# A change to a kernel

A Trainium2 kernel in Tile. Each change is traced through the code before it is run; then its result is given, and at the end why.

## The inputs

From the reference program:

~~~python
kernel_name = 'mk_macaron_d2_jaxref_r8_e0b0c8'
~~~

The reference program's inputs, by name, type and shape:

~~~text
L0_attn_x: float32 [4, 512, 128]
L0_attn_wq: float32 [128, 128]
L0_attn_wk: float32 [128, 128]
L0_attn_wv: float32 [128, 128]
L0_attn_out_w: float32 [128, 128]
L0_attn_out_b: float32 [128]
L0_ffn_q_node_w: float32 [15, 128]
L0_ffn_q_node_b: float32 [15]
L0_ffn_q_w1: float32 [16, 128, 64]
L0_ffn_q_b1: float32 [16, 64]
L0_ffn_q_w2: float32 [16, 64, 128]
L0_ffn_q_b2: float32 [16, 128]
L0_ffn_k_node_w: float32 [15, 128]
L0_ffn_k_node_b: float32 [15]
L0_ffn_k_w1: float32 [16, 128, 64]
L0_ffn_k_b1: float32 [16, 64]
L0_ffn_k_w2: float32 [16, 64, 128]
L0_ffn_k_b2: float32 [16, 128]
L0_ffn_v_node_w: float32 [15, 128]
L0_ffn_v_node_b: float32 [15]
L0_ffn_v_w1: float32 [16, 128, 64]
L0_ffn_v_b1: float32 [16, 64]
L0_ffn_v_w2: float32 [16, 64, 128]
L0_ffn_v_b2: float32 [16, 128]
L1_attn_norm_w: float32 [128]
L1_attn_W_in: float32 [128, 512]
L1_attn_conv_w: float32 [256, 4]
L1_attn_conv_b: float32 [256]
L1_attn_W_x: float32 [256, 96]
L1_attn_W_dt: float32 [64, 256]
L1_attn_b_dt: float32 [256]
L1_attn_A_log: float32 [256, 16]
L1_attn_D: float32 [256]
L1_attn_W_out: float32 [256, 128]
L1_ffn_gate_w: float32 [8, 128]
L1_ffn_gate_bias: float32 [8]
L1_ffn_w1: float32 [8, 256, 128]
L1_ffn_w2: float32 [8, 128, 256]
L1_ffn_w3: float32 [8, 256, 128]
L1_ffn_sw1: float32 [256, 128]
L1_ffn_sw2: float32 [128, 256]
L1_ffn_sw3: float32 [256, 128]
~~~

## The kernel

This version passes the check below.

~~~python
from contextlib import ExitStack
from functools import partial
from itertools import cycle
import ml_dtypes
import numpy as np
import concourse.bacc as bacc
import concourse.bass as bass
import concourse.tile as tile
from concourse import mybir
from concourse._compat import with_exitstack
from concourse.bass import ts
from concourse.bass_utils import run_bass_kernel_spmd
F32 = mybir.dt.float32
F32R = mybir.dt.float32r
BF16 = mybir.dt.bfloat16
U8 = mybir.dt.uint8
I32 = mybir.dt.int32
AF = mybir.ActivationFunctionType
ALU = mybir.AluOpType
AX = mybir.AxisListType
P = 128
B, S, D = 4, 512, 128
NT = S // P
EPS = 1e-5
LEAVES, LEAF_W, DEPTH = 16, 64, 4
NODES = LEAVES - 1
NCH = LEAVES * LEAF_W // P
TREES = 3
ALL_LEAVES = TREES * LEAVES
CONST_ROW = TREES * NODES
LEAF_LO = 64
H_LAG, T_ATTEND = 1.5, 30.0
STATE_AT = 9, 28
def _order():
    tree, expert, mixed_tree, mixed_expert = 41.0, 40.0, 74.6, 64.7
    first, head, state = 82.0, 88.0, 86.0
    order = []
    clock = 0.0
    def go(kind, b, span):
        nonlocal clock
        order.append((kind, b, clock, span))
        clock += span
    go("tree1", 0, tree)
    go("tree1", 1, tree)
    order.append(("split", 0, clock, 60.0))
    for b in range(2, B):
        go("tree1", b, mixed_tree)
    for b in range(B):
        order.append(("head", b, first + head * b, head))
    for b in range(B - 1):
        go("tree2", b, mixed_tree)
    go("expert1", 0, expert)
    go("tree2", B - 1, tree)
    begin = clock
    for b in range(1, B):
        go("expert1", b, mixed_expert)
    for b in range(B):
        order.append(("state", b, begin + state * b + STATE_AT[bool(b)], state))
    for b in range(B - 1):
        go("expert2", b, mixed_expert)
    go("expert2", B - 1, expert)
    return order
HEADS, HD = 16, 8
HALF = HEADS // 2
V_COLS = (HEADS - 1) * (HD + 1) + 32
FAR = 2.0**100
R_BIAS, R_HH, R_LH, R_HL, R_MAX = 0, 24, 56, 88, 120
EXPERTS, INTER = 8, 256
NST, RANK = 16, 64
DIN = 256
SCRATCH = 1024
KEPT = 2688
AHEAD = 3
LAG, LAG_MIX, LAG_EXPERT, LAG_STATE = 3, 3, 2, 5
CH = P // NST
ORDER = _order()
BUFS = {
    **dict(ring=8, stage=3, b1=1, b2=1, ln=2, xh=3, xl=3),
    **dict(bits=1, taken=2, mask=2, sel=1, full=3, hh=4, hl=4, tree_q=2, tree_k=2),
    **dict(vf=1, v=1, p=3, pT=3),
    **dict(q_bias=4, k_bias=2, bias=2, vv=1, rot=2, head_q=2, head_k=2, km=6, mh=1, ml=1),
    **dict(pt=6, mixed=2, o=2, oT=1),
    **dict(moe_w=2, lgT=1, u0=3, u1=3, y=2),
    **dict(hid=1, xs=2, sz=2, conv=1, xd=1, bcs=2, dt=1, dtx=1, pos=2, decay=3, states=6),
}
@with_exitstack
def macaron(ctx: ExitStack, tc: tile.TileContext, t: dict, stages: int = 6):
    nc = tc.nc
    const = ctx.enter_context(tc.tile_pool(name="const", bufs=1))
    wp = ctx.enter_context(tc.tile_pool(name="work", bufs=1))
    psum = ctx.enter_context(tc.tile_pool(name="psum", bufs=None, space=bass.MemoryType.PSUM))
    def bank(tag, bufs):
        return lambda: psum.tile([P, S], F32, tag=tag, name=tag)
    mm_tile, sp_tile, tr_tile = bank("mm", 2), bank("sp", 3), bank("tr", 1)
    ac_tile, ah_tile = bank("ac", 1), bank("ah", 1)
    hm_tile, st_tile = bank("hm", 1), bank("st", 1)
    scratch = const.tile([P, SCRATCH], F32, tag="scratch", name="scratch")
    turns, taken_of = {}, [0]
    def tiny(shape, tag, bufs=2):
        n = int(np.prod(shape[1:]))
        if tag not in turns:
            first = taken_of[0]
            taken_of[0] += bufs * n
            assert taken_of[0] <= SCRATCH
            turns[tag] = cycle([scratch[:, first + n * i : first + n * i + n] for i in range(bufs)])
        out = next(turns[tag])
        if len(shape) == 2:
            return out
        names = "abcd"[: len(shape) - 1]
        sizes = dict(zip(names, shape[1:]))
        return out.rearrange(f"p ({' '.join(names)}) -> p {' '.join(names)}", **sizes)
    def work(role, shape=(S,), dtype=F32):
        return wp.tile([P, *shape], dtype, tag=role, name=role, bufs=BUFS[role])
    def load(name, engine, dtype=F32):
        src = t[name]
        dst = const.tile(list(src.shape), dtype, tag=f"c_{name}", name=f"c_{name}")
        engine.dma_start(out=dst, in_=src)
        return dst
    def move(out, in_):
        nc.sync.dma_start(out=out.bitcast(F32), in_=in_.bitcast(F32))
    def flat(a):
        return a if len(a.shape) == 2 else a.rearrange("p a b -> p (a b)")
    def split(hi, lo, src, by=None):
        nc.scalar.copy(hi, src)
        (by or nc.gpsimd).tensor_sub(lo, src, hi)
    def load_split(name, src, shape, alloc_hi, alloc_lo, engine, by=None):
        raw = work("stage", shape)
        engine.dma_start(out=raw, in_=src)
        split(alloc_hi, alloc_lo, raw, by)
        return raw
    def mm3(ps, lhs, rhs, start=True, stop=True):
        (lh, ll), (rh, rl) = lhs, rhs
        nc.tensor.matmul(ps, lhsT=lh, rhs=rl, start=start, stop=False)
        nc.tensor.matmul(ps, lhsT=ll, rhs=rh, start=False, stop=False)
        nc.tensor.matmul(ps, lhsT=lh, rhs=rh, start=False, stop=stop)
    kept = const.tile([P, KEPT], F32, tag="kept", name="kept")
    cut = 0
    def keep(n):
        nonlocal cut
        cut += n
        assert cut <= KEPT
        return kept[:, cut - n : cut]
    rows = keep(B * S).rearrange("p (b n d) -> p b n d", b=B, n=NT)
    x = [rows[:, b] for b in range(B)]
    nc.sync.dma_start(out=x[0], in_=t["x"][0].rearrange("(n p) d -> p n d", p=P))
    small = keep(t["small"].shape[1])
    nc.sync.dma_start(out=small, in_=t["small"])
    rounded = const.tile([P, (2 + TREES) * D + 2 * EXPERTS], F32R, tag="rounded", name="rounded")
    nodes = rounded[:, :D], rounded[:, D : 2 * D]
    fb2 = rounded[:, 2 * D : (2 + TREES) * D].rearrange("p (k d) -> p k d", k=TREES)
    gate_w = rounded[:, -2 * EXPERTS : -EXPERTS], rounded[:, -EXPERTS:]
    load_split("nodes", t["nodes"], [P], *nodes, nc.scalar)
    whole = keep(2 * P).bitcast(BF16).rearrange("p (k d) -> p k d", k=4)
    nc.scalar.dma_start(out=whole, in_=t["whole"])
    leafpath, ident_h, future, future_t = (whole[:, k, :] for k in range(4))
    at = {}
    col = 0
    for name, n in SMALL:
        at[name] = small[:, col : col + n]
        col += n
    ident = at["ident"]
    def split_tree(k):
        by = nc.vector if k == 0 else None
        w = []
        for m, (n, shape) in enumerate((("fff_w1", [NCH * P]), ("fff_w2", [NCH, D]))):
            hi, lo = work("ring", shape, F32R), work("ring", shape, F32R)
            raw = load_split(n, t[f"{n}_{k}"], shape, hi, lo, nc.sync, by)
            for part, src in enumerate((hi, lo)):
                move(t["tree_parts"][:, k, 2 * m + part, :], flat(src))
            w.append((hi, lo))
        return w, raw
    def second_bias(k, raw):
        b1, b2 = work("b1", [NCH, P]), work("b2", [D])
        nc.sync.dma_start(out=b1, in_=t["fff_b1"][:, k * NCH : (k + 1) * NCH, :])
        nc.sync.dma_start(out=b2, in_=t["fff_b2"][:, k, :])
        ps = tr_tile()[:, :D]
        for c in range(NCH):
            nc.tensor.matmul(
                ps, lhsT=b1[:, c, :], rhs=raw[:, c, :], start=(c == 0), stop=(c == NCH - 1)
            )
        nc.vector.tensor_add(b2, b2, ps)
        nc.scalar.copy(fb2[:, k, :], b2)
        nc.vector.tensor_sub(fb2[LEAF_LO:, k, :], b2[LEAF_LO:], fb2[LEAF_LO:, k, :])
    tree_parts = [split_tree(0)]
    for b in range(1, B):
        nc.sync.dma_start(out=x[b], in_=t["x"][b].rearrange("(n p) d -> p n d", p=P))
    rope = aw = out_w = out_b = None
    lower = w_in = w_x = w_dt = w_out = gather = bc = None
    def late_loads():
        nonlocal rope, aw, out_w, out_b
        table = const.tile([P, 2 * S + 2 * D], F32, tag="table", name="table")
        rope = table[:, : 2 * S].rearrange("p (k s) -> p k s", k=2)
        nc.sync.dma_start(out=rope, in_=t["rope"])
        both = const.tile([P, 5, 2, D], F32R, tag="weights", name="attn_w")
        aw = [(both[:, k, 0, :], both[:, k, 1, :]) for k in range(5)]
        for k, (hi, lo) in enumerate(aw):
            load_split("attn_w", t[f"attn_w{k}"], [D], hi, lo, nc.sync)
        out_w, out_b = table[:, 2 * S : 2 * S + D], table[:, 2 * S + D :]
        nc.sync.dma_start(out=table[:, 2 * S :], in_=t["out_wb"])
        yield
    neg_b1 = keep(TREES * NCH)
    nc.vector.tensor_scalar_mul(neg_b1, at["fff_b1"], -1.0)
    def inverse_root(out, in_, eps):
        shape = list(out.shape)
        v, y, s = tiny(shape, "ir_v"), tiny(shape, "ir_y"), tiny(shape, "ir_s")
        nc.vector.tensor_scalar_add(v, in_, eps)
        nc.vector.tensor_scalar(
            y.bitcast(I32), v.bitcast(I32), -0.5, float(0x5F3759DF), ALU.mult, ALU.add
        )
        for k in range(3):
            nc.vector.tensor_mul(s, y, y)
            nc.vector.scalar_tensor_tensor(s, s, -0.5, v, ALU.mult, ALU.mult)
            nc.vector.scalar_tensor_tensor(out if k == 2 else y, s, 1.5, y, ALU.add, ALU.mult)
    def stats(b):
        st = tiny([P, NT, 6], "bn")
        mv = tiny([P, NT, 2], "mv")
        for i in range(NT):
            nc.vector.bn_stats(st[:, i, :], x[b][:, i, :])
        for i in range(NT):
            nc.vector.bn_aggr(mv[:, i, :], st[:, i, :])
        rstd, shift = tiny([P, NT], "rstd"), tiny([P, NT], "shift")
        inverse_root(rstd, mv[:, :, 1], EPS)
        nc.vector.scalar_tensor_tensor(shift, mv[:, :, 0], -1.0, rstd, ALU.mult, ALU.mult)
        return mv[:, :, 1], rstd, shift
    def layer_norm(b, rstd, shift, on_act=False):
        ln = work("ln")
        for i in range(NT):
            out, by, to = ln[:, ts(i, P)], rstd[:, i : i + 1], shift[:, i : i + 1]
            if on_act:
                nc.scalar.activation(out, x[b][:, i, :], AF.Identity, scale=by, bias=to)
            else:
                nc.gpsimd.tensor_scalar(out, x[b][:, i, :], by, to, ALU.mult, ALU.add)
        return ln
    def transposed(src, bank):
        ps = bank()
        for i in range(NT):
            nc.tensor.transpose(ps[:, ts(i, P)], src[:, ts(i, P)], ident)
        return ps
    def features(src, scale=None):
        ps = transposed(src, tr_tile)
        hi, lo = work("xh", dtype=F32R), work("xl", dtype=F32R)
        if scale is None:
            nc.scalar.copy(hi, ps)
            nc.vector.tensor_sub(lo, ps, hi)
        else:
            nc.scalar.mul(hi, ps, scale)
            nc.vector.scalar_tensor_tensor(lo, ps, scale, hi, ALU.mult, ALU.subtract)
        return hi, lo
    def fetch_tree(k):
        w = []
        for m in range(4):
            w.append(work("ring", [NCH * P], F32R))
            move(w[m], t["tree_parts"][:, k, m, :])
        w2 = [m.rearrange("p (c d) -> p c d", c=NCH) for m in w[2:]]
        return tuple(w[:2]), tuple(w2)
    def tree_prep(b, st):
        _, rstd, shift = stats(b)
        ln = layer_norm(b, rstd, shift, st.call == 0)
        yield
        st.xn = xn = features(ln)
        yield
        ps = tr_tile()
        mm3(ps, nodes, xn)
        bits = work("bits", dtype=BF16)
        nc.vector.tensor_scalar(bits, ps, at["node_b"], 0.0, ALU.add, ALU.is_ge)
        yield
        ps = tr_tile()
        nc.tensor.matmul(ps, lhsT=leafpath, rhs=bits, start=True, stop=True)
        taken = work("taken", dtype=U8)[:ALL_LEAVES]
        nc.vector.tensor_scalar(taken, ps[:ALL_LEAVES], 0.0, None, ALU.is_equal)
        rows = t["fff_taken"][st.call]
        nc.sync.dma_start(out=rows, in_=taken)
        st.masks = []
        for k in range(TREES):
            mask = work("mask", (NCH, S), U8)
            pairs = rows[k * LEAVES : (k + 1) * LEAVES].rearrange("(c l) s -> l c s", l=2)
            for m in range(2):
                nc.sync.dma_start(
                    out=mask[m * LEAF_W : (m + 1) * LEAF_W],
                    in_=pairs[m : m + 1].to_broadcast([LEAF_W, NCH, S]),
                )
            st.masks.append(mask)
        st.sel = work("sel", dtype=F32R)
        nc.vector.tensor_scalar(st.sel, ps, 0.0, None, ALU.is_equal)
    def tree_main(b, st):
        xn = st.xn
        weights = [fetch_tree(0) if st.call else tree_parts[0][0]]
        pairs = work("tree_q", (2, S), F32R), work("tree_k", (2, S), F32R)
        st.qk = [(m[:, 0, :], m[:, 1, :]) for m in pairs]
        accs = {}
        if not st.call:
            second_bias(0, tree_parts[0][1])
        def first(n):
            k, c = divmod(n, NCH)
            if c == 0:
                if k + 1 < TREES:
                    if st.call:
                        weights.append(fetch_tree(k + 1))
                    else:
                        tree_parts.append(split_tree(k + 1))
                        weights.append(tree_parts[k + 1][0])
            if c == 4 and k and not st.call:
                second_bias(k, tree_parts[k][1])
            ps = mm_tile()
            mm3(ps, [m[:, ts(c, P)] for m in weights[k][0]], xn)
            full, h = work("full"), (work("hh", dtype=F32R), work("hl", dtype=F32R))
            nc.vector.scalar_tensor_tensor(
                full, ps, neg_b1[:, n : n + 1], st.masks[k][:, c, :], ALU.max, ALU.mult
            )
            nc.scalar.copy(h[0], full)
            (nc.vector if n % 3 == 0 else nc.gpsimd).tensor_sub(h[1], full, h[0])
            return h
        def second(n, h):
            k, c = divmod(n, NCH)
            if c == 0:
                accs[k] = ac_tile()
            acc = accs[k]
            mm3(acc, [m[:, c, :] for m in weights[k][1]], h, start=(c == 0), stop=False)
            if c < NCH - 1:
                return
            nc.tensor.matmul(acc, lhsT=fb2[:, k, :], rhs=st.sel, start=False, stop=True)
            if k < 2:
                q = st.qk[k]
                scale = D**-0.5 if k == 0 else 1.0
                nc.scalar.mul(q[0], acc, scale)
                nc.vector.scalar_tensor_tensor(q[1], acc, scale, q[0], ALU.mult, ALU.subtract)
            else:
                st.vf = work("vf")
                nc.scalar.copy(st.vf, acc)
        later = Later(LAG)
        for n in range(TREES * NCH):
            h = first(n)
            later.step()
            later.add(partial(second, n, h))
            yield
        while later.queue:
            later.step()
            if later.queue:
                yield
    def tree_attention(b, st):
        v = work("v")
        nc.vector.tensor_copy(v, transposed(st.vf, tr_tile))
        yield
        den, nmx = tiny([P, NT], "den"), tiny([P, NT], "nmx")
        probs = {}
        def score(i):
            ps = sp_tile()
            mm3(ps, [m[:, ts(i, P)] for m in st.qk[0]], st.qk[1])
            nc.vector.tensor_reduce(nmx[:, i : i + 1], ps, AX.X, ALU.max, negate=True)
            probs[i] = work("p")
            nc.scalar.activation(
                probs[i], ps, AF.Exp, bias=nmx[:, i : i + 1], accum_out=den[:, i : i + 1]
            )
        def turn(i):
            ps = transposed(probs[i], sp_tile)
            probs[i] = work("pT")
            (nc.vector.tensor_copy if i % 2 else nc.scalar.copy)(probs[i], ps)
        def mix(i):
            out = sp_tile()[:, :D]
            for j in range(NT):
                nc.tensor.matmul(
                    out,
                    lhsT=probs[i][:, ts(j, P)],
                    rhs=v[:, ts(j, P)],
                    start=(j == 0),
                    stop=(j == NT - 1),
                )
            half = tiny([P, 1], "half")
            nc.vector.reciprocal(half, den[:, i : i + 1])
            nc.vector.tensor_scalar_mul(half, half, 0.5)
            nc.vector.scalar_tensor_tensor(
                x[b][:, i, :], out, half, x[b][:, i, :], ALU.mult, ALU.add
            )
        for step in range(NT + 2):
            for lag, f in enumerate((score, turn, mix)):
                if 0 <= step - lag < NT:
                    f(step - lag)
                    if step < NT + 1:
                        yield
    def head_consts():
        qs, ks = [], []
        for n, lst, name in ((4, qs, "q_bias"), (2, ks, "k_bias")):
            for u in range(n):
                stack = work(name, (2, S), F32R)
                nc.gpsimd.memset(stack.bitcast(F32), 1.0)
                for g in range(2):
                    raw = work("bias")
                    nc.sync.dma_start(out=raw[:R_HH], in_=t[name][u % 2, g])
                    nc.scalar.copy(stack[:R_HH, g, :], raw[:R_HH])
                lst.append(stack)
        vv = work("vv", (2, NT, V_COLS))
        nc.gpsimd.memset(vv, 0.0)
        by_head = vv[:, :, :, : HEADS * (HD + 1)].rearrange("p m n (h c) -> p m n h c", h=HEADS)
        for m in range(2):
            nc.gpsimd.memset(by_head[:, m, :, :, HD:], 1.0)
        return qs, ks, (vv, by_head)
    def drop_future(ps, mask):
        n = ps.shape[1]
        nc.tensor.matmul(
            ps,
            lhsT=ident_h,
            rhs=mask.unsqueeze(1).to_broadcast([P, n, P]),
            start=False,
            stop=True,
        )
    def head_prep(b, st, consts):
        all_qs, _, (_, by_head) = consts()
        st.qs = all_qs[b % 2 * 2 : b % 2 * 2 + 2]
        _, rstd, shift = stats(b)
        ln = layer_norm(b, rstd, shift)
        nc.gpsimd.tensor_add(x[b], x[b], out_b.unsqueeze(1).to_broadcast([P, NT, D]))
        yield
        xn = features(ln)
        yield
        parts = work("head_q", (2, S), F32R), work("head_k", (2, S), F32R)
        for k in range(2):
            r = [work("rot"), work("rot")]
            for m in range(2):
                ps = tr_tile()
                mm3(ps, aw[2 * k + m], xn)
                nc.vector.tensor_mul(r[m], ps, rope[:, m, :])
                yield
            nc.gpsimd.tensor_add(r[0], r[0], r[1])
            scale = HD**-0.5 if k == 0 else 1.0
            hi, lo = parts[k][:, 0, :], parts[k][:, 1, :]
            nc.scalar.mul(hi, r[0], scale)
            nc.vector.scalar_tensor_tensor(lo, r[0], scale, hi, ALU.mult, ALU.subtract)
        ps = tr_tile()
        for i in range(NT):
            mm3(ps[:, ts(i, P)], [m[:, ts(i, P)] for m in xn], aw[4])
        nc.scalar.copy(
            by_head[:, b % 2, :, :, :HD], ps.rearrange("p (n h d) -> p n h d", n=NT, h=HEADS)
        )
        st.parts = [m[:, k, :] for m in parts for k in range(2)]
        yield
    def head_stack(b, st, consts, u):
        ks = consts()[1]
        qh, ql, kh, kl = st.parts
        half = slice(u * 64, u * 64 + 64)
        for row, q, k in ((R_HH, qh, kh), (R_LH, ql, kh), (R_HL, qh, kl)):
            move(ks[u][row : row + 32], k[half])
            move(st.qs[u][row : row + 32], q[half])
        yield
    def head_keys(b, st, consts, u, g):
        ks = consts()[1]
        km = st.km[u, g] = [work("km", (2, S), F32R) for _ in range(2)]
        for j in range(4):
            nc.gpsimd.tensor_scalar(
                km[j // 2][:, j % 2, :], ks[u][:, g, :], at["head"][:, j : j + 1], 0.0, ALU.mult, ALU.add
            )
        yield
    def head_scores(b, st, u, g):
        qs, km = st.qs[u], st.km[u, g]
        nmx = st.nmx[u, g] = tiny([P, NT, 4], "hmax", 3)
        for i in range(NT):
            kw = (i + 1) * P
            each = (4, 2, 1, 1)[i]
            for j0 in range(0, 4, each):
                if i + j0:
                    yield
                view = hm_tile()[:, : each * kw].rearrange("p (h k) -> p h k", h=each)
                for n in range(each):
                    nc.tensor.matmul(
                        view[:, n, :],
                        lhsT=qs[:R_MAX, g, ts(i, P)],
                        rhs=km[(j0 + n) // 2][:R_MAX, (j0 + n) % 2, :kw],
                        start=(n == 0),
                        stop=False,
                    )
                drop_future(view[:, :, i * P :], future)
                nc.vector.tensor_reduce(nmx[:, i, j0 : j0 + each], view, AX.X, ALU.max, negate=True)
    def head_maxima(b, st, u, g):
        ps = sp_tile()
        for i in range(NT):
            nc.tensor.transpose(ps[:4, ts(i, P)], st.nmx[u, g][:, i, :], ident)
        hi, lo = work("mh", dtype=F32R), work("ml", dtype=F32R)
        nc.scalar.copy(hi[:4], ps[:4])
        nc.vector.tensor_sub(lo[:4], ps[:4], hi[:4])
        move(st.qs[u][R_MAX : R_MAX + 4, g, :], hi[:4])
        move(st.qs[u][R_MAX + 4 :, g, :], lo[:4])
        yield
    mix_later = Later(LAG_MIX)
    def head_mix(b, st, consts, u, g):
        vv = consts()[2][0]
        km, qs = st.km[u, g], st.qs[u]
        if (u, g) == (0, 0):
            st.o = work("o")
        acc = ah_tile()
        def mix(kt, prob):
            for j in range(4):
                h = u * HALF + 2 * j + g
                nc.tensor.matmul(
                    acc[32 * j : 32 * j + 32, kt * P :],
                    lhsT=vv[:, b % 2, kt, h * (HD + 1) : h * (HD + 1) + 32],
                    rhs=prob[j],
                    start=(kt == 0),
                    stop=(kt == NT - 1),
                )
        mixed = []
        def take():
            mixed.append(work("mixed"))
            nc.scalar.copy(mixed[0], acc)
        def turn():
            ps = transposed(mixed[0], sp_tile).rearrange("p (n j c) -> p n j c", n=NT, j=4)
            rden = tiny([P, NT, 4], "rden")
            nc.vector.reciprocal(rden, ps[:, :, :, HD])
            view = st.o.rearrange("p (n u j g d) -> p n u j g d", n=NT, u=2, j=4, g=2)
            nc.vector.tensor_mul(
                view[:, :, u, :, g, :],
                ps[:, :, :, :HD],
                rden.unsqueeze(3).to_broadcast([P, NT, 4, HD]),
            )
        for kt in range(NT):
            n = S - kt * P
            prob = []
            each = (1, 1, 2, 4)[kt]
            for j0 in range(0, 4, each):
                view = sp_tile()[:, : each * n].rearrange("p (h k) -> p h k", h=each)
                for j in range(each):
                    nc.tensor.matmul(
                        view[:, j, :],
                        lhsT=km[(j0 + j) // 2][:, (j0 + j) % 2, ts(kt, P)],
                        rhs=qs[:, g, kt * P :],
                        start=(j == 0),
                        stop=False,
                    )
                drop_future(view[:, :, :P], future_t)
                pt = work("pt")[:, : each * n].rearrange("p (h k) -> p h k", h=each)
                nc.scalar.activation(pt, view, AF.Exp)
                prob += [pt[:, j, :] for j in range(each)]
                mix_later.step()
                if j0 + each == 4:
                    mix_later.add(partial(mix, kt, prob))
                    if kt == NT - 1:
                        mix_later.add(take)
                        mix_later.add(turn, 1)
                if (kt, j0) != (NT - 1, 0):
                    yield
    def head_end(b, st):
        mix_later.flush()
        yield
        oT = work("oT")
        nc.scalar.copy(oT, transposed(st.o, tr_tile))
        yield
        ps = tr_tile()
        for i in range(NT):
            nc.tensor.matmul(ps[:, ts(i, P)], lhsT=oT[:, ts(i, P)], rhs=out_w, start=True, stop=True)
        nc.vector.tensor_add(flat(x[b]), flat(x[b]), ps)
    def split_experts():
        nonlocal lower
        load_split("gate_w", t["gate_w"], [EXPERTS], *gate_w, nc.sync)
        lower = keep(EXPERTS * EXPERTS).rearrange("p (a b) -> p a b", a=EXPERTS)
        nc.sync.dma_start(out=lower, in_=t["lower"])
        for e in range(EXPERTS + 1):
            w = work("moe_w", (2, 2 * INTER), F32R)
            load_split("moe", t["moe_w13"][:, e, :], [2 * INTER], w[:, 0, :], w[:, 1, :], nc.sync)
            move(t["moe_parts"][:, e], w)
            yield
    def fetch_expert(e):
        w2 = None
        if e % 4 == 0:
            n = min(8, 2 * (EXPERTS + 1 - e))
            w2 = work("ring", [8, D], F32)
            nc.sync.dma_start(out=w2[:, :n], in_=t["moe_w2"][:, 2 * e : 2 * e + n, :])
        w = work("ring", [2, 2 * INTER], F32R)
        move(w, t["moe_parts"][:, e])
        return w, w2
    def expert_prep(b, st):
        _, rstd, shift = stats(b)
        ln = layer_norm(b, rstd, shift, True)
        yield
        st.xn = xn = features(ln)
        yield
        E = EXPERTS
        ps = tr_tile()
        mm3(ps[:E], gate_w, xn)
        lgT = work("lgT")
        nc.scalar.copy(lgT[:E], ps[:E])
        yield
        ps = tr_tile()
        for i in range(NT):
            nc.tensor.transpose(ps[:, ts(i, E)], lgT[:E, ts(i, P)], ident[:E, :E])
        lg = ps[:, : NT * E].rearrange("p (n e) -> p n e", e=E)
        def g(name, shape):
            return tiny([P, *shape], f"g_{name}", 1)
        top, tot = g("top", [NT]), g("tot", [NT])
        ex, sc, bi, rank = (g(n, [NT, E]) for n in ("ex", "sc", "bi", "rank"))
        st.comb = tiny([P, NT, E], "comb")
        gt, eq = g("gt", [NT, E, E]), g("eq", [NT, E, E])
        def over(a):
            return a.unsqueeze(2).to_broadcast([P, NT, E])
        nc.vector.tensor_reduce(top, lg, AX.X, ALU.max)
        nc.vector.tensor_sub(ex, lg, over(top))
        nc.scalar.activation(ex, ex, AF.Exp)
        nc.vector.tensor_reduce(tot, ex, AX.X, ALU.add)
        nc.vector.reciprocal(tot, tot)
        nc.vector.tensor_mul(sc, ex, over(tot))
        nc.vector.tensor_add(bi, sc, at["gate_b"].unsqueeze(1).to_broadcast([P, NT, E]))
        other = bi.unsqueeze(2).to_broadcast([P, NT, E, E])
        own = bi.unsqueeze(3).to_broadcast([P, NT, E, E])
        nc.vector.tensor_tensor(gt, other, own, ALU.is_gt)
        nc.vector.tensor_tensor(eq, other, own, ALU.is_equal)
        nc.vector.tensor_mul(eq, eq, lower.unsqueeze(1).to_broadcast([P, NT, E, E]))
        nc.vector.tensor_add(gt, gt, eq)
        nc.vector.tensor_reduce(rank, gt, AX.X, ALU.add)
        nc.vector.tensor_scalar(rank, rank, 1.5, 0.25, ALU.is_lt, ALU.mult)
        nc.vector.tensor_mul(st.comb, rank, sc)
        yield
    def expert_main(b, st, last):
        xn = st.xn
        weights = [fetch_expert(e) for e in range(AHEAD)]
        def first(e, c):
            w13 = [weights[e][0][:, k, :] for k in range(2)]
            ps1, ps3 = mm_tile(), sp_tile()
            mm3(ps1, [m[:, ts(c, P)] for m in w13], xn)
            mm3(ps3, [m[:, ts(2 + c, P)] for m in w13], xn)
            u = work(f"u{c}")
            nc.scalar.activation(u, ps1, AF.Tanh, scale=0.5)
            nc.vector.scalar_tensor_tensor(u, u, 1.0, ps1, ALU.add, ALU.mult)
            nc.vector.tensor_mul(u, u, ps3)
            return u
        def second(e, h):
            w2 = weights[e - e % 4][1]
            acc = ac_tile()
            for i in range(NT):
                for c in range(2):
                    nc.tensor.matmul(
                        acc[:, ts(i, P)],
                        lhsT=h[c][:, ts(i, P)],
                        rhs=w2[:, e % 4 * 2 + c, :],
                        start=(c == 0),
                        stop=(c == 1),
                    )
            if e < EXPERTS:
                y = work("y")
                for i in range(NT):
                    nc.scalar.mul(y[:, ts(i, P)], acc[:, ts(i, P)], st.comb[:, i, e : e + 1])
                nc.gpsimd.tensor_add(flat(x[b]), flat(x[b]), y)
            else:
                nc.vector.scalar_tensor_tensor(
                    flat(x[b]), acc, 0.25, flat(x[b]), ALU.mult, ALU.add
                )
        later = Later(LAG_EXPERT)
        for e in range(EXPERTS + 1):
            if e + AHEAD < EXPERTS + 1:
                weights.append(fetch_expert(e + AHEAD))
            h = []
            for c in range(2):
                h.append(first(e, c))
                later.step()
                yield
            later.add(partial(second, e, h))
        while later.queue:
            later.step()
            if later.queue:
                yield
        if last:
            store(b)
    def state_consts():
        nonlocal w_in, w_x, w_dt, w_out, gather, bc
        all_w = load("state_w", nc.sync)
        w_x, w_out, bc = (all_w[:, k : k + 2, :] for k in (0, 2, 4))
        w_dt = flat(all_w[:, 6:8, :])
        gather = all_w[:, 8, :].rearrange("p (a k) -> p a k", a=4)
        both = const.tile([P, 2, 2 * DIN], F32R, tag="weights", name="w_in")
        w_in = both[:, 0, :], both[:, 1, :]
        load_split("w_in", t["w_in"], [2 * DIN], *w_in, nc.sync)
        A = keep(2 * NST)
        nc.scalar.activation(A, at["A_log"], AF.Exp)
        nc.vector.tensor_scalar_mul(A, A, -1.0)
        taps = keep(10)
        nc.vector.tensor_scalar_mul(taps, at["conv"], 0.5)
        nc.vector.tensor_scalar_mul(w_out, w_out, 0.5)
        return A, taps
    def state_prep(b, st, consts):
        _, taps = consts()
        var, rstd, shift = stats(b)
        rms = tiny([P, NT], "rms")
        nc.vector.tensor_mul(rms, rstd, rstd)
        nc.vector.tensor_mul(rms, rms, var)
        inverse_root(rms, rms, EPS)
        ln = layer_norm(b, rstd, shift, True)
        nc.gpsimd.tensor_add(flat(x[b]), flat(x[b]), ln)
        hid = work("hid")
        for i in range(NT):
            nc.gpsimd.tensor_scalar(
                hid[:, ts(i, P)], ln[:, ts(i, P)], rms[:, i : i + 1], 0.0, ALU.mult, ALU.add
            )
        yield
        xn = features(hid, at["norm_w"])
        yield
        xs, sz = work("xs", (2, S)), work("sz", (2, S))
        st.xs, st.sz = xs, sz
        for c in range(2):
            ps = st_tile()
            mm3(ps, [m[:, ts(c, P)] for m in w_in], xn)
            tap = taps[:, c * 4 : c * 4 + 4]
            cv = work("conv")
            nc.vector.tensor_scalar(cv, ps, tap[:, 3:4], taps[:, 8 + c : 9 + c], ALU.mult, ALU.add)
            for k in range(1, 4):
                nc.vector.scalar_tensor_tensor(
                    cv[:, k:], ps[:, : S - k], tap[:, 3 - k : 4 - k], cv[:, k:], ALU.mult, ALU.add
                )
            nc.scalar.activation(xs[:, c, :], cv, AF.Tanh)
            nc.vector.scalar_tensor_tensor(xs[:, c, :], xs[:, c, :], 1.0, cv, ALU.add, ALU.mult)
            yield
        for c in range(2):
            ps = st_tile()
            mm3(ps, [m[:, ts(2 + c, P)] for m in w_in], xn)
            nc.scalar.activation(sz[:, c, :], ps, AF.Tanh, scale=0.5)
            nc.vector.scalar_tensor_tensor(sz[:, c, :], sz[:, c, :], 1.0, ps, ALU.add, ALU.mult)
            yield
        ps = st_tile()
        for c in range(2):
            nc.tensor.matmul(ps, lhsT=w_x[:, c, :], rhs=xs[:, c, :], start=(c == 0), stop=(c == 1))
        xd = work("xd")
        nc.scalar.copy(xd, ps)
        yield
        st.bcs = bcs = work("bcs", (2, S))
        for k in range(2):
            ps = st_tile()
            nc.tensor.matmul(ps, lhsT=bc[:, k, :], rhs=xd, start=True, stop=True)
            nc.scalar.copy(bcs[:, k, :], ps)
            yield
        u, e = work("dt", (2, S)), work("dtx", (2, S))
        pos = []
        for c in range(2):
            ps = st_tile()
            nc.tensor.matmul(ps, lhsT=w_dt[:, ts(c, P)], rhs=xd, start=True, stop=True)
            b_dt = at["b_dt"][:, c : c + 1]
            nc.scalar.activation(e[:, c, :], ps, AF.Abs, bias=b_dt)
            pos.append(work("pos"))
            nc.vector.tensor_scalar(pos[c], ps, b_dt, 0.0, ALU.add, ALU.max)
            yield
        nc.scalar.activation(e, e, AF.Exp, scale=-1.0)
        nc.vector.tensor_scalar_add(u, e, 1.0)
        nc.vector.scalar_tensor_tensor(e, u, 1.0, e, ALU.subtract, ALU.subtract)
        nc.scalar.activation(u, u, AF.Ln)
        for c in range(2):
            nc.gpsimd.tensor_sub(pos[c], pos[c], e[:, c, :])
            nc.vector.tensor_add(u[:, c, :], u[:, c, :], pos[c])
        dt, dtx = u, e
        nc.gpsimd.tensor_mul(dtx, dt, xs)
        yield
        for m, src in enumerate((dt, dtx)):
            for c in range(2):
                nc.sync.dma_start(
                    out=t["state_rows"][b, m, c].rearrange("r g s -> g r s"),
                    in_=src[:, c, :],
                )
        yield
    def spread(out, rows):
        src = rows.unsqueeze(1).to_broadcast([CH, NST, *rows.shape[1:]])
        nc.sync.dma_start(out=out, in_=src)
    def state_main(b, st, consts):
        A = consts()[0]
        xs, sz, bcs = st.xs, st.sz, st.bcs
        accs = {}
        def sums(c, a, hs):
            if a == 0:
                accs[c] = ah_tile()
            for g in range(4):
                nc.tensor.matmul(
                    accs[c][32 * g : 32 * g + 32, :],
                    lhsT=gather[:, a, :],
                    rhs=hs[g],
                    start=(a == 0),
                    stop=(a == 3),
                )
        def close(c):
            nc.vector.scalar_tensor_tensor(
                xs[:, c, :], xs[:, c, :], at["D"][:, c : c + 1], accs[c], ALU.mult, ALU.add
            )
            nc.gpsimd.tensor_mul(xs[:, c, :], xs[:, c, :], sz[:, c, :])
        later = Later(LAG_STATE)
        for c in range(2):
            for a in range(4):
                hs = []
                rows = t["state_rows"][b, :, c, CH * a : CH * a + CH]
                for g in range(4):
                    k = c * NST + 4 * g + a
                    if g % 2 == 0:
                        decay, states = work("decay", (2, S)), work("states", (2, S))
                        spread(decay, rows[0, :, g : g + 2, :])
                        spread(states, rows[1, :, g : g + 2, :])
                    dA, h = decay[:, g % 2, :], states[:, g % 2, :]
                    hs.append(h)
                    nc.scalar.activation(dA, dA, AF.Exp, scale=A[:, k : k + 1])
                    nc.vector.tensor_mul(h, h, bcs[:, 0, :])
                    nc.vector.tensor_tensor_scan(h, dA, h, 0.0, ALU.mult, ALU.add)
                    nc.gpsimd.tensor_mul(h, h, bcs[:, 1, :])
                    later.step()
                    yield
                later.add(partial(sums, c, a, hs))
                if a == 3:
                    later.add(partial(close, c))
        while later.queue:
            later.step()
            yield
        ps = tr_tile()
        for i in range(NT):
            for c in range(2):
                nc.tensor.matmul(
                    ps[:, ts(i, P)],
                    lhsT=xs[:, c, ts(i, P)],
                    rhs=w_out[:, c, :],
                    start=(c == 0),
                    stop=(c == 1),
                )
        nc.vector.tensor_add(flat(x[b]), flat(x[b]), ps)
    def store(b):
        nc.sync.dma_start(out=t["out"][b].rearrange("(n p) d -> p n d", p=P), in_=x[b])
    jobs = []
    calls = iter(range(2 * B))
    def job(start, end, steps, gen, *after):
        jobs.append(Job(start, end, steps, gen, after))
        return jobs[-1]
    def once(f):
        made = []
        def get():
            if not made:
                made.append(f())
            return made[0]
        return get
    def early(f):
        f()
        yield
    heads, states = once(head_consts), once(state_consts)
    done = [None] * B
    def needs(*a):
        return [j for j in a if j is not None]
    def add_tree(b, start, span):
        st = State()
        st.call = next(calls)
        p = job(start - 15, start - 4, 4, tree_prep(b, st), *needs(done[b]))
        m = job(start, start + span, TREES * NCH + LAG, tree_main(b, st), p)
        start += span + 1
        done[b] = job(start, start + T_ATTEND, 3 * NT, tree_attention(b, st), m)
    keys, mixes = [], []
    def add_head(b, start, span):
        st = State()
        st.km, st.nmx = {}, {}
        quad = span / 4
        p = job(start - 32, start - 12, 6, head_prep(b, st, heads), *needs(done[b]))
        for q in range(4):
            u, g = q // 2, q % 2
            s0 = start + quad * q
            if g == 0:
                p = job(
                    s0 - 11, s0 - 10, 1, head_stack(b, st, heads, u), p, *keys[-3:-2], *mixes[-6:-5]
                )
            keys.append(job(s0 - 6, s0 - 5, 1, head_keys(b, st, heads, u, g), p))
            a = job(s0, s0 + quad, 11, head_scores(b, st, u, g), keys[-1])
            s0 += quad
            m = job(s0 + 0.1 * quad, s0 + quad, 1, head_maxima(b, st, u, g), a)
            s0 += quad * (H_LAG - 1)
            mixes.append(job(s0, s0 + quad, 11, head_mix(b, st, heads, u, g), m, *mixes[-1:]))
        s0 += quad * 1.25
        done[b] = job(s0, s0 + 0.25 * quad, 3, head_end(b, st), mixes[-1])
    def add_expert(b, start, span, last):
        st = State()
        p = job(start - 25, start - 8, 4, expert_prep(b, st), *needs(done[b]))
        steps = 2 * (EXPERTS + 1) + LAG_EXPERT
        done[b] = job(start, start + span, steps, expert_main(b, st, last), p)
    def add_state(b, start, span):
        st = State()
        p = job(start - 45, start - 2, 13, state_prep(b, st, states), *needs(done[b]))
        done[b] = job(start, start + span, 33 + LAG_STATE, state_main(b, st, states), p)
    job(2.0, 32.0, 1, late_loads())
    for kind, b, start, span in ORDER:
        if kind == "tree1" or (kind == "tree2" and stages > 2):
            add_tree(b, start, span)
        elif kind == "head" and stages > 2:
            add_head(b, start, span)
        elif kind == "split" and stages > 2:
            job(start, start + span, EXPERTS + 1, split_experts())
        elif kind == "expert1" and stages > 3:
            add_expert(b, start, span, False)
        elif kind == "state" and stages > 4:
            if b == 0:
                job(start - 60, start - 50, 1, early(states))
            add_state(b, start, span)
        elif kind == "expert2" and stages > 5:
            add_expert(b, start, span, True)
    while jobs:
        nxt = min(jobs, key=Job.when)
        nxt.step()
        jobs = [j for j in jobs if not j.done]
    if stages < 6:
        for b in range(B):
            store(b)
class State:
    pass
class Later:
    def __init__(self, lag):
        self.lag, self.queue = lag, []
    def add(self, call, more=0):
        self.queue.append([self.lag + more, call])
    def step(self):
        for item in self.queue:
            item[0] -= 1
        while self.queue and self.queue[0][0] <= 0:
            self.queue.pop(0)[1]()
    def flush(self):
        while self.queue:
            self.queue.pop(0)[1]()
class Job:
    def __init__(self, start, end, steps, gen, after):
        self.start, self.end, self.steps, self.gen, self.after = start, end, steps, gen, after
        self.k, self.done = 0, False
    def when(self):
        return self.start + (self.end - self.start) * self.k / self.steps
    def step(self):
        for a in self.after:
            while not a.done:
                a.step()
        try:
            next(self.gen)
        except StopIteration:
            self.done = True
        self.k += 1
SMALL = [
    ("ident", P),
    ("node_b", 1),
    ("fff_b1", TREES * NCH),
    ("gate_b", EXPERTS),
    ("norm_w", 1),
    ("head", 4),
    ("conv", 10),
    ("b_dt", 2),
    ("A_log", 2 * NST),
    ("D", 2),
]
def _head_rows():
    rows = []
    for u in range(2):
        for j in range(4):
            for d in range(HD):
                for g in range(2):
                    rows.append((u * HALF + 2 * j + g) * HD + d)
    return np.array(rows)
def _rounded(v):
    m, e = np.frexp(np.asarray(v, np.float64))
    return np.ldexp(np.rint(m * 4096) / 4096, e)
def _constants():
    f = np.float32
    leafpath = np.zeros((P, P), f)
    leafpath[CONST_ROW, ALL_LEAVES:LEAF_LO] = 1.0
    leafpath[CONST_ROW, LEAF_LO + ALL_LEAVES :] = 1.0
    for k in range(TREES):
        for leaf in range(LEAVES):
            node = 0
            for d in range(DEPTH):
                right = leaf >> (DEPTH - 1 - d) & 1
                for base in (0, LEAF_LO):
                    leafpath[k * NODES + node, base + k * LEAVES + leaf] += -1.0 if right else 1.0
                    leafpath[CONST_ROW, base + k * LEAVES + leaf] += right
                node = 2 * node + 1 + right
    rows = _head_rows()
    half = D // 2
    freqs = f(1.0) / f(10000.0) ** (np.arange(half, dtype=f) / f(half))
    ang = freqs[:, None] * np.arange(S, dtype=f)[None, :]
    sin, cos = np.sin(ang), np.cos(ang)
    rope = np.stack([np.concatenate([cos, cos]), np.concatenate([-sin, sin])], axis=1)[rows]
    pos = np.arange(S, dtype=np.float64)
    q_bias = np.zeros((2, 2, R_HH, S), np.float64)
    k_bias = np.zeros((2, 2, R_HH, S), np.float64)
    for c in range(6):
        k_bias[:, :, 4 * c : 4 * c + 4] = pos if c in (0, 3) else 1.0
    for h in range(HEADS):
        u, j, g = h // HALF, h % HALF // 2, h % 2
        slope = np.float64(f(2.0 ** (-8.0 * (h + 1) / HEADS)))
        up = _rounded(slope)
        for c, part in ((0, up), (3, slope - up)):
            q_bias[u, g, 4 * c + j] = part
            lost = -part * pos
            q_bias[u, g, 4 * (c + 1) + j] = _rounded(lost)
            q_bias[u, g, 4 * (c + 2) + j] = lost - _rounded(lost)
    row = np.arange(P)
    of_row = np.where(row < R_HH, row % 4, (row - R_HH) % 32 // HD)
    of_row[R_MAX:] = row[R_MAX:] % 4
    head = (of_row[:, None] == np.arange(4)).astype(f)
    k_after_q = np.triu(np.full((P, P), -FAR, f), 1)
    lower = np.tril(np.ones((EXPERTS, EXPERTS), f), -1)
    gather = np.zeros((P, 4, 32), f)
    bc = np.zeros((P, 2, P), f)
    for p in range(P):
        for a in range(4):
            gather[p, a, a * CH + p // NST] = 1.0
        for k in range(2):
            bc[RANK + k * NST + p % NST, k, p] = 1.0
    return {
        "whole": np.stack([leafpath, np.eye(P, dtype=f), k_after_q, k_after_q.T], axis=1).astype(
            ml_dtypes.bfloat16
        ),
        "rope": rope.astype(f),
        "q_bias": q_bias.astype(f),
        "k_bias": k_bias.astype(f),
        "lower": np.broadcast_to(lower, (P, EXPERTS, EXPERTS)),
        "state_w": np.concatenate([np.zeros((P, 4, P), f), bc, np.zeros((P, 2, P), f), gather.reshape(P, 1, P)], axis=1),
    }, head
def _arrays(a):
    f = np.float32
    def padded(m, rows, cols):
        out = np.zeros((rows, cols), f)
        out[: m.shape[0], : m.shape[1]] = m
        return out
    def by_chunk(v):
        return v.reshape(-1, P, *v.shape[1:]).swapaxes(0, 1)
    arrays, head = _constants()
    arrays["x"] = a["L0_attn_x"]
    fff = {n: [a[f"L0_ffn_{k}_{n}"] for k in "qkv"] for n in ("node_w", "node_b", "w1", "b1", "w2", "b2")}
    arrays["nodes"] = padded(np.concatenate(fff["node_w"]).T, P, P)
    fb2 = np.zeros((P, TREES, D), f)
    for k in range(TREES):
        arrays[f"fff_w1_{k}"] = fff["w1"][k].transpose(1, 0, 2).reshape(D, LEAVES * LEAF_W)
        arrays[f"fff_w2_{k}"] = by_chunk(fff["w2"][k].reshape(LEAVES * LEAF_W, D))
        for base in (0, LEAF_LO):
            fb2[base + k * LEAVES : base + (k + 1) * LEAVES, k] = fff["b2"][k]
    arrays["fff_b2"] = fb2
    b1 = np.zeros((NCH, TREES, 2, LEAF_W, P), f)
    for k in range(TREES):
        for leaf in range(LEAVES):
            for base in (0, LEAF_LO):
                b1[leaf // 2, k, leaf % 2, :, base + k * LEAVES + leaf] = fff["b1"][k][leaf]
    arrays["fff_b1"] = b1.transpose(2, 3, 1, 0, 4).reshape(P, TREES * NCH, P)
    rows = _head_rows()
    for k, n in enumerate(("wq", "wk")):
        w = a[f"L0_attn_{n}"]
        arrays[f"attn_w{2 * k}"] = w[rows].T
        arrays[f"attn_w{2 * k + 1}"] = w[(rows + D // 2) % D].T
    arrays["attn_w4"] = a["L0_attn_wv"].T
    out_b = np.broadcast_to(a["L0_attn_out_b"], (P, D))
    arrays["out_wb"] = np.concatenate([a["L0_attn_out_w"].T, out_b], axis=1)
    arrays["gate_w"] = a["L1_ffn_gate_w"].T
    w13 = [np.concatenate([a[f"L1_ffn_w{n}"], a[f"L1_ffn_sw{n}"][None]]) for n in "13"]
    arrays["moe_w13"] = np.concatenate(w13, axis=1).transpose(2, 0, 1)
    w2 = np.concatenate([a["L1_ffn_w2"], a["L1_ffn_sw2"][None]])
    arrays["moe_w2"] = by_chunk(w2.transpose(0, 2, 1).reshape(-1, D))
    arrays["w_in"] = a["L1_attn_W_in"]
    w = arrays["state_w"]
    w[:, 0:2] = by_chunk(padded(a["L1_attn_W_x"], DIN, P))
    w[:, 2:4] = by_chunk(a["L1_attn_W_out"])
    w[:, 6:8] = padded(a["L1_attn_W_dt"], P, DIN).reshape(P, 2, P)
    parts = {
        "ident": np.eye(P, dtype=f),
        "fff_b1": np.concatenate([v.reshape(-1, P) for v in fff["b1"]]).T,
        "node_b": padded(np.concatenate(fff["node_b"])[:, None], P, 1),
        "gate_b": np.broadcast_to(a["L1_ffn_gate_bias"], (P, EXPERTS)),
        "norm_w": a["L1_attn_norm_w"][:, None],
        "head": head,
        "conv": np.concatenate(
            [by_chunk(a["L1_attn_conv_w"]).reshape(P, -1), by_chunk(a["L1_attn_conv_b"])], axis=1
        ),
        "b_dt": by_chunk(a["L1_attn_b_dt"]),
        "A_log": by_chunk(a["L1_attn_A_log"].reshape(-1)),
        "D": by_chunk(a["L1_attn_D"]),
    }
    assert all(parts[n].shape == (P, k) for n, k in SMALL)
    arrays["small"] = np.concatenate([parts[n] for n, _ in SMALL], axis=1)
    return {n: np.ascontiguousarray(v) for n, v in arrays.items()}
def build(arrays, stages=6):
    nc = bacc.Bacc("TRN2", target_bir_lowering=False, num_devices=1)
    t = {
        n: nc.dram_tensor(f"in_{n}", v.shape, mybir.dt.from_np(v.dtype), kind="ExternalInput").ap()
        for n, v in arrays.items()
    }
    t["tree_parts"] = nc.dram_tensor("tree_parts", (P, TREES, 4, NCH * P), F32R).ap()
    t["moe_parts"] = nc.dram_tensor("moe_parts", (P, EXPERTS + 1, 2, 2 * INTER), F32R).ap()
    t["fff_taken"] = nc.dram_tensor("fff_taken", (2 * B, ALL_LEAVES, S), U8).ap()
    t["state_rows"] = nc.dram_tensor("state_rows", (B, 2, 2, P // 4, 4, S), F32).ap()
    t["out"] = nc.dram_tensor("out", (B, S, D), F32, kind="ExternalOutput").ap()
    with tile.TileContext(nc, auto_bufs=True) as tc:
        macaron(tc, t, stages)
    return nc
def kernel(**inputs):
    arrays = _arrays({n: np.asarray(v) for n, v in inputs.items()})
    nc = build(arrays)
    r = run_bass_kernel_spmd(nc, [{f"in_{n}": v for n, v in arrays.items()}], core_ids=[0])
    return r.results[0]["out"]
~~~

## The check

Each version is built for the chip and then run in the instruction-level simulator with its race detector on. The run must end, and the outputs must be finite and agree with the reference within bounds. A version can fail by a data race, a semaphore race, a deadlock, NaN or inf, wrong values, a read of memory that it has not written, or a refusal by the build. The simulator fills memory that was never written with NaN and refuses most reads of bytes that still belong to an earlier tile. Tile gives a tile its slot at its first write; tiles of one tag take their slots in the order in which the code first writes them, while other ready work may be reordered; a deadlock over slots is found when the kernel is built. The race detector takes semaphore waits and drains, with what follows from them, as order. Queue order serves between TensorE's matmuls and transposes, except in the row-tile case below; on another engine it does not order a compute instruction's write after an earlier compute instruction's read, whatever the distance. It also counts as data races, when nothing orders them, two engines on one PSUM bank and 32-partition quadrant, reads included; two matmuls from different row tiles of one tiling mode into one bank and quadrant; and two Pool instructions in which different Q7 cores both read or both write the same 16 partitions, the cores being counted from each operand's start partition. A wait on an engine's compute instruction covers its earlier compute instructions. Most reads of SBUF or PSUM bytes last written under another tensor's name are refused, padding included.

## Change 1, to the kernel above

~~~diff
--- before.py
+++ after.py
@@ -69,7 +69,7 @@
 NST, RANK = 16, 64
 DIN = 256
 SCRATCH = 1024
-KEPT = 2688
+KEPT = 2752
 AHEAD = 3
 LAG, LAG_MIX, LAG_EXPERT, LAG_STATE = 3, 3, 2, 5
 CH = P // NST
@@ -150,9 +150,9 @@
     fb2 = rounded[:, 2 * D : (2 + TREES) * D].rearrange("p (k d) -> p k d", k=TREES)
     gate_w = rounded[:, -2 * EXPERTS : -EXPERTS], rounded[:, -EXPERTS:]
     load_split("nodes", t["nodes"], [P], *nodes, nc.scalar)
-    whole = keep(2 * P).bitcast(BF16).rearrange("p (k d) -> p k d", k=4)
+    whole = keep((P + S) // 2).bitcast(BF16)
     nc.scalar.dma_start(out=whole, in_=t["whole"])
-    leafpath, ident_h, future, future_t = (whole[:, k, :] for k in range(4))
+    leafpath, future = whole[:, :P], whole[:, P:]
     at = {}
     col = 0
     for name, n in SMALL:
@@ -394,15 +394,6 @@
         for m in range(2):
             nc.gpsimd.memset(by_head[:, m, :, :, HD:], 1.0)
         return qs, ks, (vv, by_head)
-    def drop_future(ps, mask):
-        n = ps.shape[1]
-        nc.tensor.matmul(
-            ps,
-            lhsT=ident_h,
-            rhs=mask.unsqueeze(1).to_broadcast([P, n, P]),
-            start=False,
-            stop=True,
-        )
     def head_prep(b, st, consts):
         all_qs, _, (_, by_head) = consts()
         st.qs = all_qs[b % 2 * 2 : b % 2 * 2 + 2]
@@ -454,21 +445,29 @@
         nmx = st.nmx[u, g] = tiny([P, NT, 4], "hmax", 3)
         for i in range(NT):
             kw = (i + 1) * P
-            each = (4, 2, 1, 1)[i]
+            each = 2 if i < 2 else 1
             for j0 in range(0, 4, each):
                 if i + j0:
                     yield
                 view = hm_tile()[:, : each * kw].rearrange("p (h k) -> p h k", h=each)
+                nc.tensor.matmul(
+                    view,
+                    lhsT=qs[:R_MAX, g, ts(i, P)],
+                    rhs=km[j0 // 2][:R_MAX, j0 % 2 : j0 % 2 + each, :kw],
+                    start=True,
+                    stop=True,
+                )
                 for n in range(each):
-                    nc.tensor.matmul(
+                    nc.vector.tensor_tensor_reduce(
                         view[:, n, :],
-                        lhsT=qs[:R_MAX, g, ts(i, P)],
-                        rhs=km[(j0 + n) // 2][:R_MAX, (j0 + n) % 2, :kw],
-                        start=(n == 0),
-                        stop=False,
+                        view[:, n, :],
+                        future[:, S - kw :],
+                        -1.0,
+                        float(np.finfo(np.float32).max),
+                        ALU.add,
+                        ALU.min,
+                        nmx[:, i, j0 + n : j0 + n + 1],
                     )
-                drop_future(view[:, :, i * P :], future)
-                nc.vector.tensor_reduce(nmx[:, i, j0 : j0 + each], view, AX.X, ALU.max, negate=True)
     def head_maxima(b, st, u, g):
         ps = sp_tile()
         for i in range(NT):
@@ -522,11 +521,19 @@
                         lhsT=km[(j0 + j) // 2][:, (j0 + j) % 2, ts(kt, P)],
                         rhs=qs[:, g, kt * P :],
                         start=(j == 0),
-                        stop=False,
+                        stop=(j == each - 1),
                     )
-                drop_future(view[:, :, :P], future_t)
                 pt = work("pt")[:, : each * n].rearrange("p (h k) -> p h k", h=each)
                 nc.scalar.activation(pt, view, AF.Exp)
+                nc.gpsimd.affine_select(
+                    pt[:, :, :P],
+                    pt[:, :, :P],
+                    [[0, each], [1, P]],
+                    ALU.is_ge,
+                    0.0,
+                    base=0,
+                    channel_multiplier=-1,
+                )
                 prob += [pt[:, j, :] for j in range(each)]
                 mix_later.step()
                 if j0 + each == 4:
@@ -990,7 +997,7 @@
         for k in range(2):
             bc[RANK + k * NST + p % NST, k, p] = 1.0
     return {
-        "whole": np.stack([leafpath, np.eye(P, dtype=f), k_after_q, k_after_q.T], axis=1).astype(
+        "whole": np.concatenate([leafpath, np.zeros((P, S - P), f), k_after_q], axis=1).astype(
             ml_dtypes.bfloat16
         ),
         "rope": rope.astype(f),
~~~

### Trace

1. The hunks, in order.
 - `KEPT` goes from 2688 to 2752: the columns of `kept`.
 - `whole` goes from `keep(2 * P)` to `keep((P + S) // 2)`, is now a flat bf16 view, and is split into `leafpath` and a 512-wide `future`. `ident_h` and `future_t` go.
 - `drop_future` is removed.
 - `head_scores`: `each` becomes 2,2,1,1, with one matmul per `hm` bank (start and stop both True). The mask and maximum become `tensor_tensor_reduce` on Vector, written in place in PSUM, with the accumulator in `nmx`.
 - `head_mix`: the mask matmul goes, the last score matmul stops the group, and `affine_select` on Pool masks `pt` after `Exp`.
 - The host array `whole` becomes `[leafpath, zeros, k_after_q]`.

2. Does `kept` still fit? Columns: rows 2048; `small` 128+1+24+8+1+4+10+2+32+2 = 212; `whole` (128+512)/2 = 320; `neg_b1` 24; `lower` 64; `A` 32; `taps` 10. The sum is 2710, under 2752. The growth is 256 bytes per partition, which is small.

3. Do the host and device shapes of `whole` agree? Host: 128 + (512-128) + 128 = 640 bf16 columns. Device: 320 F32 columns bitcast to 640 bf16. `nc.scalar.dma_start(out=whole, in_=t["whole"])` writes all of them, so each byte that `leafpath` and `future` name is written. `leafpath` is `whole[:, :128]`, still [128,128] for `lhsT`. No printed line still uses `ident_h`, `future_t` or `drop_future`; both former callers are edited.

4. Is the mask slice right? `future[:, S - kw :]` has width kw. For i=0, kw=128, the slice is columns 384..511, which is `k_after_q` alone. For i=1 it is 128 zeros and then the mask; for i=3 it is all 512, with 384 zeros first. Partition is the query and the free axis is the key: `np.triu(..., 1)` puts -2^100 where key > query. That matches the last key block of query block i.

5. The merged matmul. i=0: j0=0 and 2, `km[0]` and `km[1]`, `j0 % 2` = 0, slice 0:2, rhs [120,2,128], output 256 columns. i=1: [120,2,256], 512 columns, exactly one bank. i=2: j0=0..3, `km[0],km[0],km[1],km[1]`, slots 0,1,0,1, 384 columns. i=3: 512 columns. `view` has the same [each, kw] shape. One matmul with start=True overwrites everything it names, so no written-bits question remains for this group.

6. The Vector instruction. `view` is the only PSUM tensor input and `future` is in SBUF, so the limit of one PSUM tensor input in the Trainium skill's "PSUM — Partial Sum Buffer" page holds. The output is fp32, so the PSUM write width is legal. By its operands it forms (view + mask) * -1 and reduces with min from FLT_MAX, giving minus the causal maximum; masked entries become about +2^100 and never win, since the diagonal is always allowed. `nmx[:, i, j0 + n : j0 + n + 1]` covers 0..3 for each i: i=0 fills 0,1 then 2,3. All 16 entries are filled before `head_maxima`. The in-place result is not read again. The Trainium skill does not say how this instruction's argument order is laid out; the printed values fit scale, initial value, op0, op1, accumulator.

7. Scheduling. The trips in `head_scores` go from 11 to 12 while the job still declares 11 steps. Is maxima traced too early? The twelfth step falls at s0 + quad, maxima at s0 + 1.1 quad, and `Job.step` first exhausts every job in `after`. `hmax` has three turns, and the fourth score job starts 3 quads later. Each `hm` tile is one bank and finishes with its own reduces; PE and Vector are ordered there through Tile's dependencies. No cycle appears.

8. The mix groups. For kt=0, each=1, n=512: start and stop True. For kt=2, each=2, n=256: j=0 starts and j=1 has stop=True. For kt=3, each=4, n=128: j=3 stops. Within a bank only j=0 clears the bits, and the others fall on clear bits in disjoint columns, so they overwrite. The removed mask matmul was the last write into that bank; the `Exp` now depends on the last score matmul instead.

9. `affine_select`. Partition p is the key and the free index is the query, so the condition is -p + q >= 0. The kept part is query >= key, right for the diagonal block that fills the first 128 columns of every `view`. Pattern [[0,each],[1,128]] matches `pt[:, :, :P]`. The operands are in SBUF, so Pool may touch them. Input and output start at partition 0, so each Q7 core reads and writes its own 16 partitions. `mix` reads `pt` later under the same tile, and Tile adds the wait on Pool. The `pt` slots' first writer is still the activation.

10. What does `nc.scalar.activation(pt, view, AF.Exp)` now see? Before, masked places held about -2^100 and gave 0. Now they hold the raw future score minus the causal maximum. That maximum, by step 6, excludes future keys, so it does not bound them. How large can the excess be?

11. The bias follows from `_constants`. `q_bias` carries the slope against `k_bias = pos`, and `-part * pos` against 1, so each score contains slope * (key - query). For a future key this is positive. Head h=0 has slope 2^(-8/16) = 0.70711. In block kt=0, with query 0 and key 127, the bias is 0.70711 * 127 = 89.80. The causal maximum of query 0 is its own score, with bias 0. The argument of Exp is 89.80 + (q0·k127 - q0·k0). The fp32 exponential exceeds FLT_MAX above 88.72. Keys 126 (89.10) and 127 for query 0, and key 127 for query 1 (up to 89.10), lie above that when the content difference is small. Queries 128, 256 and 384 repeat the pattern against keys 255, 383 and 511, in each of the four batches.

12. Could the data avoid it? Every one of those content differences at the largest bias, 89.80, would have to be below about -1.1. Query 0 of four batches and three further block corners give sixteen chances at the largest bias alone, and differences of either sign are to be expected. For h=1 the slope is 0.5 and the bias 63.5, so only h=0 is in danger from the bias itself. An inf in `pt` is therefore nearly certain. The Trainium skill's "ScalarE: Activation LUTs" page describes range clamping and special values but no cap that would keep this result finite.

13. Does the inf reach the output? `affine_select` chooses rather than multiplies, so it would write 0.0 over the inf at every such place, and `mix` would see finite numbers. The values would then be right. But `pt` itself holds inf between the activation and the select, and Pool reads it; a check for inf on the way meets it at the first h=0, kt=0 activation.

14. Weighing. Space, shapes, mask alignment, PSUM groups and ordering close in steps 2 to 9. The one fault is the exponential taken before masking, which overflows for the steepest head. It does not depend on the schedule. The doubt is whether the simulator objects to an inf that is overwritten later; if not, the version would pass. The forecast is inf on the way.

Verdict before the run: it produces NaN or inf (chance of passing: 27 in 100).

### Result

The version produced NaN or inf.

~~~text
NonfiniteError: dt.float32@sp_1671_set:[[512, 128], [1, 512]]_acted has 6 nonfinite elements, 0.0091552734375%
~~~

## Trying a fix

Step 13 found this fault, on the arithmetic of steps 10 to 12. The message's `sp_1671_set`, suffixed `_acted`, likely names the `Exp` result of an `sp` score bank: 128 partitions by 512 columns. Its 6 nonfinite elements of 65536 give 0.00915 percent, the few far-future corners.

~~~diff
--- before.py
+++ after.py
@@ -525,4 +525,5 @@
                     )
                 pt = work("pt")[:, : each * n].rearrange("p (h k) -> p h k", h=each)
+                nc.vector.tensor_scalar(view[:, :, :P], view[:, :, :P], 80.0, None, ALU.min)
                 nc.scalar.activation(pt, view, AF.Exp)
                 nc.gpsimd.affine_select(
~~~

All future places lie in the first P columns of each view, so the cap bounds them: exp(80) is about 5.5e34, and the select then writes 0.0. Kept scores lie near or below zero and stay unchanged. The cap has one fp32 PSUM input, needs no space, and Tile orders it between the matmuls and `Exp`. What remains is a fault hidden behind the overflow, such as wrong maxima, a refused select or a Pool race. Chance of passing: 84 in 100.

The patched version passed the check.

The pass confirms that the capped `Exp` stays finite and that `affine_select` zeroes the future places with right values; the patched version was not run on a chip. The cap cures the overflow at its source and keeps the select on Pool. It gives up a direct step from the matmuls to `Exp`: one Vector pass over the first `P` columns of each view now stands between them. The run did not test the value 80.0 against others.

## Why change 1 failed

The rule comes from the message: a nonfinite activation result stops the run, even if a later instruction would overwrite it. Before the change, `drop_future(view[:, :, :P], future_t)` added about -2^100 to the future places before `Exp`, so they gave 0. With the select choosing 0.0 for those places, a chip would likely end with right values even without the cap (not run).

The trace in hindsight. The forecast before the change's run was right. Steps 10 and 11 decided it, and step 13 placed the stop at the activation. The result settles the doubt of step 14, whether an inf that is overwritten later is refused, and the data question of step 12: some elements did overflow. The operand order in step 6 was inferred from values, and the choosing of 0.0 in step 13 was an assumption about `affine_select`; the patched version keeps both instructions and passes, which supports both readings, the select over finite inputs only.

To carry over. When a mask moves from before an exponential to after it, compute the largest masked score minus the maximum actually subtracted, position bias included, and compare it with about 88.72, since this check refuses an inf even if a later select would overwrite it.
